# Moving the FFN-bias staging tiles from the small-constants overlay into the overlay under `res`

A Trainium2 kernel in raw Bass, reviewed for correctness before it was run.

## The reference

~~~python
import numpy as np
import jax
import jax.numpy as jnp
def _softmax(x, axis=-1):
    return jax.nn.softmax(x, axis=axis)
def _gelu(x):
    return jax.nn.gelu(x, approximate=True)
def _silu(x):
    return jax.nn.silu(x)
def _sigmoid(x):
    return jax.nn.sigmoid(x)
def _layernorm(x, axis=-1, eps=1e-05):
    m = jnp.mean(x, axis=axis, keepdims=True)
    v = jnp.var(x, axis=axis, keepdims=True)
    return (x - m) / jnp.sqrt(v + eps)
def _scatter_add(tgt, idx, src, axis=0):
    return tgt.at[idx].add(src)
def _segment_sum(src, seg, n):
    return jax.ops.segment_sum(src, seg, n)
kernel_name = 'mk_adaln_ffn_d1_seqx_r4_8bed85'
def setup_inputs(seed: int=0):
    np.random.seed(seed)
    _w = jnp.asarray
    def _rec_inputs():
        import jax
        import jax.numpy as jnp
        _rk = jax.random.key(seed)
        x = -0.000125 + 0.9999 * jax.random.normal(jax.random.fold_in(_rk, 1), (64, 64, 1024), jnp.float32)
        _lenS = 64 - jax.random.randint(jax.random.fold_in(_rk, 7), (64,), 0, max(1, 64 // 4) + 1, jnp.int32)
        _lenS2 = 64 - jax.random.randint(jax.random.fold_in(_rk, 8), (64,), 0, max(1, 64 // 4) + 1, jnp.int32)
        cond_128 = 0.0061147 + 1.02565 * jax.random.normal(jax.random.fold_in(_rk, 11), (64, 128), jnp.float32)
        fside_S_0 = -0.022604 + 0.987366 * jax.random.normal(jax.random.fold_in(_rk, 12), (64,), jnp.float32)
        return (x, cond_128, fside_S_0)
    x, cond_128, fside_S_0 = _rec_inputs()
    def _L0_cond_setup():
        import jax, jax.numpy as jnp
        import numpy as np
        from jax import lax
        N, C_IN, L = (32, 64, 1024)
        C_OUT, K, GROUPS = (64, 9, 4)
        C_DIM, PAD, STRIDE = (128, 4, 1)
        key = jax.random.key(seed)
        k1, k2, k3, k4, k5 = jax.random.split(key, 5)
        x = jax.random.normal(k1, (N, C_IN, L), dtype=jnp.float32)
        c = jax.random.normal(k2, (N, C_DIM), dtype=jnp.float32)
        weight = jax.random.normal(k3, (C_OUT, C_IN // GROUPS, K), dtype=jnp.float32)
        c_weight = jax.random.normal(k4, (C_OUT, C_DIM), dtype=jnp.float32)
        bias = jax.random.normal(k5, (C_OUT,), dtype=jnp.float32)
        return {'x': x, 'c': c, 'weight': weight, 'c_weight': c_weight, 'bias': bias}
    _L0_cond_all = _L0_cond_setup()
    _L0_cond_in = {k: v for k, v in _L0_cond_all.items() if k in ('weight', 'c_weight')}
    del _L0_cond_all
    def _L0_ffn_setup():
        import jax, jax.numpy as jnp
        import numpy as np
        B, T, D_IN, D_OUT = (8, 512, 1024, 1024)
        N_LORAS, RANK = (16, 32)
        SCALING = 1.0
        key = jax.random.key(seed)
        ks = jax.random.split(key, 8)
        std = 1.0 / D_IN ** 0.5
        x = jax.random.normal(ks[0], (B, T, D_IN), dtype=jnp.float32)
        idx = jax.random.randint(ks[1], (B,), 0, N_LORAS)
        gate = jax.nn.one_hot(idx, N_LORAS, dtype=jnp.float32)
        kernel = jax.random.normal(ks[2], (D_IN, D_OUT), dtype=jnp.float32) * std
        bias = jnp.zeros((D_OUT,), dtype=jnp.float32)
        lora_A = jax.random.normal(ks[3], (N_LORAS, RANK, D_IN), dtype=jnp.float32) * std
        lora_B = jax.random.normal(ks[4], (N_LORAS, D_OUT, RANK), dtype=jnp.float32) * 0.01
        lora_A_shared = jax.random.normal(ks[5], (RANK, D_IN), dtype=jnp.float32) * std
        lora_B_shared = jax.random.normal(ks[6], (D_OUT, RANK), dtype=jnp.float32) * 0.01
        return {'x': x, 'gate': gate, 'kernel': kernel, 'bias': bias, 'lora_A': lora_A, 'lora_B': lora_B, 'lora_A_shared': lora_A_shared, 'lora_B_shared': lora_B_shared}
    _L0_ffn_all = _L0_ffn_setup()
    _L0_ffn_in = {k: v for k, v in _L0_ffn_all.items() if k in ('gate', 'kernel', 'bias', 'lora_A', 'lora_B', 'lora_A_shared', 'lora_B_shared')}
    del _L0_ffn_all
    return {'x': x, 'cond_128': cond_128, 'fside_S_0': fside_S_0, 'L0_cond_weight': _L0_cond_in['weight'], 'L0_cond_c_weight': _L0_cond_in['c_weight'], 'L0_ffn_gate': _L0_ffn_in['gate'], 'L0_ffn_kernel': _L0_ffn_in['kernel'], 'L0_ffn_bias': _L0_ffn_in['bias'], 'L0_ffn_lora_A': _L0_ffn_in['lora_A'], 'L0_ffn_lora_B': _L0_ffn_in['lora_B'], 'L0_ffn_lora_A_shared': _L0_ffn_in['lora_A_shared'], 'L0_ffn_lora_B_shared': _L0_ffn_in['lora_B_shared']}
def reference(x, cond_128, fside_S_0, L0_cond_weight, L0_cond_c_weight, L0_ffn_gate, L0_ffn_kernel, L0_ffn_bias, L0_ffn_lora_A, L0_ffn_lora_B, L0_ffn_lora_A_shared, L0_ffn_lora_B_shared):
    import jax
    import jax.numpy as jnp
    def _L0_cond_ref(x, c, weight, c_weight, bias):
        import jax, jax.numpy as jnp
        import numpy as np
        from jax import lax
        N, C_IN, L = (32, 64, 1024)
        C_OUT, K, GROUPS = (64, 9, 4)
        C_DIM, PAD, STRIDE = (128, 4, 1)
        out = lax.conv_general_dilated(x, weight, window_strides=(STRIDE,), padding=[(PAD, PAD)], dimension_numbers=('NCH', 'OIH', 'NCH'), feature_group_count=GROUPS)
        ctx = jnp.einsum('nd,od->no', c, c_weight)
        out = out + ctx[:, :, None] + bias[None, :, None]
        return out
    def _L0_ffn_ref(x, gate, kernel, bias, lora_A, lora_B, lora_A_shared, lora_B_shared):
        import jax, jax.numpy as jnp
        import numpy as np
        B, T, D_IN, D_OUT = (8, 512, 1024, 1024)
        N_LORAS, RANK = (16, 32)
        SCALING = 1.0
        base_out = jnp.matmul(x, kernel) + bias
        b = gate.shape[0]
        x_flat = x.reshape(b, -1, x.shape[-1])
        A_eff = jnp.einsum('bn,nri->bri', gate, lora_A)
        B_eff = jnp.einsum('bn,nor->bor', gate, lora_B)
        Ax = jnp.einsum('bri,bti->btr', A_eff, x_flat)
        delta_flat = jnp.einsum('bor,btr->bto', B_eff, Ax)
        Ax_s = jnp.einsum('ri,bti->btr', lora_A_shared, x_flat)
        delta_flat = delta_flat + jnp.einsum('or,btr->bto', lora_B_shared, Ax_s)
        delta = delta_flat.reshape(x.shape[:-1] + (kernel.shape[-1],))
        return base_out + (SCALING * delta).astype(base_out.dtype)
    x = x + _L0_ffn_ref(_L0_cond_ref(x, cond_128, L0_cond_weight, L0_cond_c_weight, fside_S_0), L0_ffn_gate, L0_ffn_kernel, L0_ffn_bias, L0_ffn_lora_A, L0_ffn_lora_B, L0_ffn_lora_A_shared, L0_ffn_lora_B_shared)
    return x
_drawn_inputs = setup_inputs
def setup_inputs(seed=0):
    import zlib
    import numpy as np
    out = dict(_drawn_inputs(seed))
    spreads = {'L0_ffn_bias': (0.0, 0.8)}
    factors = {}
    for name, (base, spread) in spreads.items():
        noise = np.random.default_rng([zlib.crc32(name.encode()), seed]).standard_normal(out[name].shape)
        drawn = base * np.exp(spread * noise) if base else spread * noise
        out[name] = jnp.asarray(drawn.astype(out[name].dtype))
    for name, factor in factors.items():
        out[name] = (out[name] * factor).astype(out[name].dtype)
    return out
~~~

## The kernel before

This version failed with a data race:

~~~text
RaceCondition: Single-core race (core 0)
WRITE(b_cur) without proper synchronization with prior op READ(bias_hi) that updates bias_put to 16, but this WRITE only waited on bias_put >= 0. Both are SDMA packets (numbered per (queue, engine) ring, over the whole run, in the order their producers registered them): prior is packets on HWDGE queue of SP (qSPDynamicHW) engines 0,1,2,3,4,5,6,7,8,9,10,11,12,13,14,15 (#23 on engine 0); current is packets on HWDGE queue of SP (qSPDynamicHW) engines 0,1,2,3,4,5,6,7,8,9,10,11,12,13,14,15 (#27 on engine 0): the two DMAs spray these bytes over their engines differently (or the simulator does not kn [cut]
Prior Instruction I-77 :  SP DMACopy wait:S[bias_split]>=2 out=[dt.float32@b_cur_set+98304:[[1024, 1], [64, 16], [1, 64]]] in=[dt.float32@bias_hi_set:[[64, 16], [1, 1], [1, 64]]] queue=qSPDynamicHW mode=Copy oob_is_err=True cce_op=AluOpType.bypass single_packet=False ant_dge_precooked=False  update:S[bias_put]+=16
Current Instruction I-85 :  SP DMACopy wait:S[be_lod]>=1 out=[dt.float32@b_cur_set:[[1024, 32], [1, 512]]] in=[dt.float32@be_hi_set:[[2048, 32], [1, 512]]] queue=qSPDynamicHW mode=Copy oob_is_err=True cce_op=AluOpType.bypass single_packet=False ant_dge_precooked=False  update:S[b_first]+=16
~~~

Parts that the change does not touch are left out, as marked.

~~~python
import numpy as np
import concourse.bass as bass
from concourse import mybir
from contextlib import ExitStack
F32 = mybir.dt.float32
F32R = mybir.dt.float32r
ALU = mybir.AluOpType
ACT = mybir.ActivationFunctionType
AX = mybir.AxisListType
P = 128
NS, C, L = 64, 64, 1024
D = 1024
G, CG, TAPS = 4, 16, 9
CD = 128
NL, R = 16, 32
NB = 8
SB = NS // NB
J = 8
CH, CL = 4, 4
MB = L // J + 1
HALO = TAPS // 2
KC = 8
R8, RQ = 8, R // 8
STACK = 3 * R
ROWS = STACK + 2
PAD = J - 1
WIN = 2 * J
XM = [0, 17, 33, 49, 66, 82, 98, 114, MB]
XC = len(XM) - 1
XH = 4
XSPLIT = XM[XH]
XLOAD = XSPLIT * J - HALO
FIRST = ((0, 0), (1, 0), (0, 1), (1, 1))
ORDER = ((0, 0), (0, 1), (1, 0), (1, 1))
CT = 4
def adaln_ffn(nc, x, cond, cond_bias, conv_w, cond_w, gate, kern, bias,
              lora_a, lora_b, lora_as, lora_bs, out):
    b_scratch = nc.dram_tensor("b_scratch", [2, NB, R, D], F32, kind="Internal").ap()
    x_v = x.rearrange("n (g ch cl) l -> ch (n g) cl l", g=G, ch=CH)
    x_t = x.rearrange("n (g co) l -> g n co l", g=G)
    out_t = out.rearrange("n (g co) l -> g n co l", g=G)
    kern_v = kern.rearrange("(ma mm jh jl) d -> ma jh mm (jl d)", ma=4, mm=32, jh=4)
    la_v = lora_a.rearrange("n (r q) l -> (n r) q l", q=RQ)
    lb_v = lora_b.rearrange("n (o8 ol) r -> (n o8) (ol r)", o8=R8)
    bias_v = bias.rearrange("(o8 oh ol) -> oh o8 ol", o8=R8, oh=2)
    ctx = ExitStack()
    with ctx:
        def sb(name, shape, dt=F32):
            return ctx.enter_context(nc.sbuf_tensor(name, shape, dt))
        def ps(name, shape):
            return ctx.enter_context(nc.psum_tensor(name, shape, F32))
        def sem(name):
            return ctx.enter_context(nc.semaphore(name))
        def early(*specs):
            with ExitStack() as own:
                return [own.enter_context(nc.sbuf_tensor(*s)) for s in specs]
        w_hi = sb("w_hi", [P, KC, D], F32R)
        w_raw, = early(("w_raw", [P, KC, D], F32))
        w_lo = sb("w_lo", [P, KC, D], F32R)
        y_hi0, y_lo0 = sb("y_hi0", [P, 2, KC, P], F32R), sb("y_lo0", [P, 2, KC, P], F32R)
        z_all, as_rep, bs_rep = early(("z_all", [C, WIN, CG, J], F32), ("as_rep", [P, L], F32),
                                      ("bs_rep", [P, R, R], F32))
        y_hi1, y_lo1 = sb("y_hi1", [P, 2, KC, P], F32R), sb("y_lo1", [P, 2, KC, P], F32R)
        _, be_raw = early(("res_front", [P, 2, D], F32), ("be_raw", [P, RQ, 512], F32))
        _, be_lo = early(("res_front2", [P, 2, D], F32), ("be_lo", [P, RQ, 512], F32R))
        bs_t, _, as_st, bs_st = early(("bs_t", [P, D], F32), ("res_mid", [P, D], F32),
                                      ("as_st", [P, KC, P], F32R), ("bs_st", [P, D], F32R))
        res = sb("res", [P, G, D])
        la, = early(("la", [P, RQ, L], F32))
        be_hi = sb("be_hi", [P, RQ, 512], F32R)
        ax_st, ax_sum = sb("ax_st", [P, 2 * P], F32R), sb("ax_sum", [R, 2 * P])
        a_cur = sb("a_cur", [P, KC, 2, R], F32R)
        sb("front_rest", [P, D])
        lb, = early(("lb", [P, 2, 2048], F32))
        x_in = sb("x_in", [P, CL, L + 2 * HALO])
        x_tr = sb("x_tr", [P, MB, SB, G])
        x_hi, x_lo = sb("x_hi", [P, 2, MB, SB], F32R), sb("x_lo", [P, 2, MB, SB], F32R)
        t_hi, t_lo = sb("t_hi", [P, G, WIN, CG], F32R), sb("t_lo", [P, G, WIN, CG], F32R)
        y_add, y_stage = sb("y_add", [P, 2, 512]), sb("y_stage", [P, 2, 512])
        (w_pad, cond_nat, cw_nat, cond_t, cw_rep, cbias, bias_rep, ones, gate_nat, gate_rep, diag,
         bias_nat, bias_hi, bias_lo) = early(
            ("w_pad", [C, CG, PAD + TAPS + PAD], F32), ("cond_nat", [NS, CD], F32), ("cw_nat", [C, CD], F32),
            ("cond_t", [CD, NS], F32), ("cw_rep", [P, G, J, CG], F32), ("cbias", [1, C], F32),
            ("bias_rep", [1, G, J, CG], F32), ("ones", [1, NS], F32), ("gate_nat", [NB, NL], F32),
            ("gate_rep", [NB, NL, R8], F32), ("diag", [P, R8], F32),
            ("bias_nat", [16, 64], F32), ("bias_hi", [16, 64], F32R), ("bias_lo", [16, 64], F32R))
        a_eff = sb("a_eff", [P, NB, KC, R])
        b_cur = sb("b_cur", [P, D], F32R)
        ctx_all = sb("ctx_all", [P, G, NS])
        ident = sb("ident", [P, P])
        gmix = sb("gmix", [P, NB, R8])
        y_hi, y_lo = (y_hi0, y_hi1), (y_lo0, y_lo1)
        main = [ps(f"main{i}", [P, D]) for i in range(2)]
        conv = [ps(f"conv{i}", [P, 512]) for i in range(2)]
        spare = ps("spare", [P, 512])
        rank = ps("rank", [P, 512])
        ident_ready, halo_zero, pad_zero = sem("ident_ready"), sem("halo_zero"), sem("pad_zero")
        cw_in, cond_in, cbias_in, gate_in = sem("cw_in"), sem("cond_in"), sem("cbias_in"), sem("gate_in")
        as_in, bs_in, bias_in, bias_put = sem("as_in"), sem("bs_in"), sem("bias_in"), sem("bias_put")
        x_first = [sem(f"x_first{i}") for i in range(2)]
        kern_in = [sem(f"kern_in{ma}") for ma in range(4)]
        la_in, lb_in = [sem(f"la_in{q}") for q in range(RQ)], sem("lb_in")
        z_done, t_tr, thi_done, tlo_done = sem("z_done"), sem("t_tr"), sem("thi_done"), sem("tlo_done")
        cond_tr, cond_cp, cwrep_done, biasrep_done = sem("cond_tr"), sem("cond_cp"), sem("cwrep_done"), sem("biasrep_done")
        ctx_mm, ctx_done = sem("ctx_mm"), sem("ctx_done")
        gate_cp, gate_tr, diag_done, gmix_done = sem("gate_cp"), sem("gate_tr"), sem("diag_done"), sem("gmix_done")
        bs_turned, bs_hi, bs_lo = sem("bs_turned"), sem("bs_hi"), sem("bs_lo")
        as_hi, as_lo = sem("as_hi"), sem("as_lo")
        bias_split, ones_put = sem("bias_split"), sem("ones_put")
        w_mm, w_sum, whi_done, wlo_done = sem("w_mm"), sem("w_sum"), sem("whi_done"), sem("wlo_done")
        a_mm, a_done, b_mm, b_turned = sem("a_mm"), sem("a_done"), sem("b_mm"), sem("b_turned")
        be_hid, be_lod, be_out, b_first = sem("be_hid"), sem("be_lod"), sem("be_out"), sem("b_first")
        x0_hi, x0_lo, x0_pool, y0_lo = sem("x0_hi"), sem("x0_lo"), sem("x0_pool"), sem("y0_lo")
        x_loaded, xt_done, xhi_done, xlo_done = sem("x_loaded"), sem("xt_done"), sem("xhi_done"), sem("xlo_done")
        conv_ready, conv_free = sem("conv_ready"), sem("conv_free")
        y_turned, yhi_done, ylo_done = sem("y_turned"), sem("yhi_done"), sem("ylo_done")
        ahi_done, acur_done, b_loaded = sem("ahi_done"), sem("acur_done"), sem("b_loaded")
        ax_ready, ax_half, ax_summed = sem("ax_ready"), sem("ax_half"), sem("ax_summed")
        axhi_done, axlo_done = sem("axhi_done"), sem("axlo_done")
        tile_done, main_free = sem("tile_done"), sem("main_free")
        res_in = [sem(f"res_in{g}") for g in range(G)]
        stored = [sem(f"stored{g}") for g in range(G)]
        block = ctx.enter_context(nc.Block())
        def y_part(y, h, t, mh):
            return y[h][:, t, 4 * mh:4 * mh + 4, :].rearrange("p k s -> p (k s)")
        def x_part(t, half):
            m0, m1 = ((0, XSPLIT), (XSPLIT, MB))[half]
            return t[:, m0:m1, :]
        def b_half(n):
            return b_cur[0:ROWS, :].rearrange("p (oh o8 ol) -> p o8 oh ol", oh=2, o8=R8)[:, 4 * n:4 * n + 4]
        def ordered(t, jl):
            return t.rearrange("p (q l) (h m) -> p q l h m", l=2, h=4)[:, :, jl]
        def natural(t, jl):
            return t.rearrange("p (q m h l) -> p q h m l", m=32, h=4, l=2)[:, :, :, :, jl]
        def w_bank(m):
            return (spare, rank)[m % 2][:, :]
        def a_out(q):
            return conv[q % 2][:, :].rearrange("p (b k m) -> p b k m", b=2, m=32)
        def load_first(eng, half, chs):
            at, end = ((0, XLOAD), (XLOAD, L))[half]
            for ch in chs:
                eng.dma_start(x_in[ch * 32:(ch + 1) * 32, :, HALO + at:HALO + end],
                              x_v[ch, 0:32, :, at:end]).then_inc(x_first[half], 16)
        def load_w(eng, ma, jhs):
            for jh in jhs:
                eng.dma_start(w_raw[jh * 32:(jh + 1) * 32, 2 * ma:2 * ma + 2, :].rearrange("m j d -> m (j d)"),
                              kern_v[ma, jh]).then_inc(kern_in[ma], 16)
        def load_shared(eng, q):
            eng.dma_start(as_rep[q * R:(q + 1) * R, :], lora_as).then_inc(as_in, 16)
            eng.dma_start(bs_rep[q * R:(q + 1) * R, :, :], lora_bs.rearrange("(p o) r -> p o r", p=R)).then_inc(bs_in, 16)
        @block.sync
        def _(sp):
            load_first(sp, 0, (0, 1))
            load_shared(sp, 0)
            load_shared(sp, 1)
            load_first(sp, 1, (0, 1))
            for oh in range(2):
                sp.dma_start(bias_nat[oh * 8:(oh + 1) * 8, :], bias_v[oh]).then_inc(bias_in, 16)
            for ma in range(4):
                load_w(sp, ma, (0, 1))
            for q in range(RQ):
                sp.dma_start(la[:, q, :], la_v[:, q, :]).then_inc(la_in[q], 16)
            sp.wait_ge(xt_done, XC)
            sp.dma_start(lb[:, :, :].rearrange("p h f -> p (h f)"), lb_v).then_inc(lb_in, 16)
            sp.wait_ge(bias_split, 2)
            for i, t in enumerate((bias_hi, bias_lo)):
                sp.dma_start(b_cur[STACK + i:STACK + i + 1, :].bitcast(F32), t[:, :].bitcast(F32)).then_inc(bias_put, 16)
            def load_res(b, g):
                sp.dma_start(res[:, g, :], x_t[g, bass.ds(b * SB, SB)]).then_inc(res_in[g], 16)
            def load_x(b):
                for ch in range(CH):
                    sp.dma_start(x_in[ch * 32:(ch + 1) * 32, :, HALO:HALO + L],
                                 x_v[ch, bass.ds(b * 32, 32)]).then_inc(x_loaded, 16)
            def load_b(b):
                for q, part in enumerate((0, 1, 0)):
                    sp.dma_start(b_cur[q * R:(q + 1) * R, :].bitcast(F32).rearrange("r (a d) -> r a d", a=1),
                                 b_scratch[part, bass.ds(b, 1), :, :].rearrange("a r d -> r a d")).then_inc(b_loaded, 16)
            def store(b, g):
                sp.wait_ge(main_free, b * G + (g + 1))
                put(b, g)
            def put(b, g):
                sp.dma_start(out_t[g, bass.ds(b * SB, SB)], res[:, g, :]).then_inc(stored[g], 16)
            sp.wait_ge(bs_hi, 1)
            sp.wait_ge(bs_lo, 1)
            load_res(0, 0)
            load_res(0, 1)
            sp.wait_ge(be_hid, 1)
            sp.wait_ge(be_lod, 1)
            for oh in range(2):
                for q, part in enumerate((be_hi, be_lo, be_hi)):
                    sp.dma_start(b_cur[q * R:(q + 1) * R, oh * 512:(oh + 1) * 512].bitcast(F32),
                                 part[oh * 64:oh * 64 + R, 0, :].bitcast(F32)).then_inc(b_first, 16)
            sp.wait_ge(b_mm, RQ)
            sp.wait_ge(halo_zero, 4)
            load_x(1)
            sp.wait_ge(be_hid, RQ)
            sp.wait_ge(be_lod, RQ)
            for i, part in enumerate((be_hi, be_lo)):
                for oh in range(2):
                    for bq in range(2):
                        row = oh * 64 + bq * R
                        sp.dma_start(b_scratch[i, bq * 4:(bq + 1) * 4, :, oh * 512:(oh + 1) * 512].rearrange("b r d -> r b d"),
                                     part[row:row + R, :, :].bitcast(F32)).then_inc(be_out, 16)
            sp.wait_ge(b_first, 96)
            sp.wait_ge(be_out, 128)
            load_res(0, 2)
            load_res(0, 3)
            def turns(b, more_x=True, more_res=True):
                sp.wait_ge(main_free, b * G + 1)
                if not (isinstance(b, int) and b == 0):
                    sp.wait_ge(stored[3], b * 16)
                    load_res(b, 3)
                put(b, 0)
                if more_x:
                    sp.wait_ge(xt_done, (b + 2) * XC)
                    load_x(b + 2)
                store(b, 1)
                if more_res:
                    sp.wait_ge(stored[0], (b + 1) * 16)
                    load_res(b + 1, 0)
                store(b, 2)
                if more_res:
                    sp.wait_ge(stored[1], (b + 1) * 16)
                    load_res(b + 1, 1)
            def begin(b):
                sp.wait_ge(tile_done, b * G)
                load_b(b)
                store(b - 1, 3)
                sp.wait_ge(stored[2], b * 16)
                load_res(b, 2)
            turns(0)
            with sp.Fori(1, NB - 2) as b:
                begin(b)
                turns(b)
            begin(NB - 2)
            turns(NB - 2, more_x=False)
            begin(NB - 1)
            turns(NB - 1, more_x=False, more_res=False)
            for h in range(2):
                sp.wait_ge(main_free, NB * G + h)
                half = slice(h * 512, (h + 1) * 512)
                sp.dma_start(out_t[G - 1, (NB - 1) * SB:NB * SB, :, half], res[:, G - 1, half]).then_inc(stored[G - 1], 16)
            for g in range(G):
                sp.wait_ge(stored[g], 16 * (NB + (g == G - 1)))
        @block.gpsimd
        def _(pool):
            nc.gpsimd.memset(ident[:, :], 0.0).then_inc(ident_ready, 1)
            pool.wait_ge(ident_ready, 1)
            nc.gpsimd.affine_select(out=ident[:, :], in_=ident[:, :], compare_op=ALU.not_equal, fill=1.0,
                                    base=0, pattern=[[-1, P]], channel_multiplier=1).then_inc(ident_ready, 1)
            nc.gpsimd.memset(ones[:, :], 1.0).then_inc(biasrep_done, 1)
            pool.wait_ge(cbias_in, 16)
            nc.gpsimd.tensor_copy(bias_rep[:, :, :, :], cbias[:, :].rearrange("a (g c) -> a g c", g=G)
                                  .unsqueeze(2).broadcast_to([1, G, J, CG])).then_inc(biasrep_done, 1)
            for half in range(2):
                if half == 1:
                    pool.wait_ge(as_lo, 2)
                    pool.wait_ge(bs_lo, 1)
                pool.wait_ge(x0_hi, 2 * half + 2)
                nc.gpsimd.tensor_tensor(x_part(x_lo[:, 1], half), x_part(x_tr[:, :, :, 1], half),
                                        x_part(x_hi[:, 1], half).bitcast(F32), ALU.subtract).then_inc(x0_pool, 1)
                if half == 0:
                    pool.wait_ge(x0_pool, 1)
                    for jl in range(2):
                        pool.wait_ge(as_hi, jl + 1)
                        nc.gpsimd.tensor_tensor(ordered(as_st[2 * R:STACK], jl), natural(as_rep[2 * R:STACK, :], jl),
                                                ordered(as_st[2 * R:STACK], jl).bitcast(F32), ALU.subtract).then_inc(as_lo, 1)
                    pool.wait_ge(bs_hi, 1)
                    nc.gpsimd.tensor_tensor(bs_st[R:2 * R, :], bs_t[R:2 * R, :], bs_st[R:2 * R, :].bitcast(F32),
                                            ALU.subtract).then_inc(bs_lo, 1)
            def x_low(u, h, t, count=1):
                pool.wait_ge(xhi_done, u * 2 + (t + 1))
                nc.gpsimd.tensor_tensor(x_lo[:, t], x_tr[:, :, :, 2 * h + t], x_hi[:, t].bitcast(F32),
                                        ALU.subtract).then_inc(xlo_done, count)
            def y_low(u, h, i, order=ORDER):
                t, mh = order[i]
                pool.wait_ge(yhi_done, u * CT + (i + 1))
                nc.gpsimd.tensor_tensor(y_part(y_lo, h, t, mh), y_stage[:, i % 2, :],
                                        y_part(y_hi, h, t, mh).bitcast(F32), ALU.subtract).then_inc(ylo_done, 1)
            def w_low(k):
                pool.wait_ge(whi_done, k + 1)
                nc.gpsimd.tensor_tensor(w_lo[:, k, :], w_raw[:, k, :], w_hi[:, k, :].bitcast(F32),
                                        ALU.subtract).then_inc(wlo_done, 1)
            def a_low(b):
                pool.wait_ge(ahi_done, b + 1)
                nc.gpsimd.tensor_tensor(
# ... lines 287 to 292 left out
            pool.wait_ge(bias_split, 1)
            nc.gpsimd.tensor_tensor(bias_lo[:, :], bias_nat[:, :], bias_hi[:, :].bitcast(F32),
                                    ALU.subtract).then_inc(bias_split, 1)
            x_low(1, 1, 0, count=3)
# ... lines 297 to 329 left out
        def _(act):
            act.dma_start(w_pad[:, :, PAD:PAD + TAPS], conv_w).then_inc(cw_in, 16)
            act.dma_start(cond_nat[:, :], cond).then_inc(cond_in, 16)
            act.dma_start(cw_nat[:, :], cond_w).then_inc(cond_in, 16)
            load_first(act, 0, (2, 3))
            act.dma_start(cbias[:, :], cond_bias.rearrange("(a c) -> a c", a=1)).then_inc(cbias_in, 16)
            act.dma_start(gate_nat[:, :], gate).then_inc(gate_in, 16)
            load_shared(act, 2)
            load_first(act, 1, (2, 3))
            act.wait_ge(cond_tr, 1)
            nc.scalar.activation(cond_t[:, :], rank[:, 0:NS], ACT.Copy).then_inc(cond_cp, 1)
            for w in range(2):
                act.wait_ge(t_tr, w + 1)
# ... lines 343 to 345 left out
            act.wait_ge(gate_in, 16)
            nc.scalar.activation(gate_rep[:, :, :], gate_nat[:, :].unsqueeze(2).broadcast_to([NB, NL, R8]),
                                 ACT.Copy).then_inc(gate_cp, 1)
            for ma in range(4):
                load_w(act, ma, (2, 3))
            for half in range(2):
# ... lines 352 to 354 left out
                if half == 0:
                    act.wait_ge(as_in, 48)
                    for jl in range(2):
                        nc.scalar.activation(ordered(as_st[0:STACK], jl), natural(as_rep[0:STACK, :], jl),
                                             ACT.Copy).then_inc(as_hi, 1)
                    act.wait_ge(bs_turned, 1)
                    nc.scalar.activation(bs_st[0:STACK, :], bs_t[0:STACK, :], ACT.Copy).then_inc(bs_hi, 1)
            def y_high(u, h, i, order=ORDER):
                t, mh = order[i]
# ... lines 364 to 391 left out
            act.wait_ge(bias_in, 32)
            nc.scalar.activation(bias_hi[:, :], bias_nat[:, :], ACT.Copy).then_inc(bias_split, 1)
            w_high(2)
            w_high(3)
# ... lines 396 to 432 left out
        def _(dve):
            nc.vector.memset(w_pad[:, :, 0:PAD], 0.0).then_inc(pad_zero, 1)
            nc.vector.memset(w_pad[:, :, PAD + TAPS:], 0.0).then_inc(pad_zero, 1)
            nc.vector.memset(x_in[:, :, 0:HALO], 0.0).then_inc(halo_zero, 1)
            nc.vector.memset(x_in[:, :, HALO + L:], 0.0).then_inc(halo_zero, 1)
            dve.wait_ge(ident_ready, 2)
            nc.vector.tensor_reduce(diag[:, :], ident[:, :].rearrange("p (n r) -> p r n", r=R8), AX.X, ALU.add).then_inc(diag_done, 1)
            dve.wait_ge(pad_zero, 2)
            dve.wait_ge(cw_in, 16)
            wide = PAD + TAPS + PAD
            nc.vector.tensor_copy(z_all[:, :, :, :], bass.AP(w_pad[:, :, :].tensor, 0, [[CG * wide, C], [1, WIN], [wide, CG], [1, J]])
                                  ).then_inc(z_done, 1)
            dve.wait_ge(cond_cp, 1)
            nc.vector.tensor_copy(cw_rep[:, :, :, :], rank[:, NS:NS + C].rearrange("p (g c) -> p g c", g=G)
                                  .unsqueeze(2).broadcast_to([P, G, J, CG])).then_inc(cwrep_done, 1)
            def t_low(w):
# ... lines 449 to 498 left out
            def a_turn(q):
                dve.wait_ge(a_mm, q + 1)
                nc.vector.transpose(a_eff[:, :, :, q * R8:(q + 1) * R8].rearrange("p (h b) k r -> p h k b r", h=2),
                                    a_out(q)).then_inc(a_done, 1)
            def b_turn(s):
                dve.wait_ge(b_mm, s + 1)
                nc.vector.transpose(
                    be_raw[:, :, :].rearrange("p b (o i) -> p i b o", o=R8)[:, s * 16:(s + 1) * 16],
                    conv[s % 2][:, :].rearrange("p (i r) -> p i r", r=R)).then_inc(b_turned, 1)
            dve.wait_ge(halo_zero, 2)
# ... lines 509 to 516 left out
            dve.wait_ge(bs_in, 48)
            nc.vector.transpose(bs_t[0:STACK, :].rearrange("r (p o) -> r o p", p=R), bs_rep[0:STACK, :, :]).then_inc(bs_turned, 1)
            dve.wait_ge(diag_done, 1)
            dve.wait_ge(gate_tr, 1)
            nc.vector.tensor_tensor(gmix[:, :, :], diag[:, :].unsqueeze(1).broadcast_to([P, NB, R8]),
                                    spare[:, 0:NB].unsqueeze(2).broadcast_to([P, NB, R8]), ALU.mult).then_inc(gmix_done, 1)
            dve.wait_ge(ctx_done, 1)
            dve.wait_ge(x_first[1], 64)
# ... lines 525 to 602 left out
        def _(pe):
# ... lines 604 to 612 left out
            pe.wait_ge(cond_in, 32)
            nc.tensor.transpose(rank[:, 0:NS], cond_nat[:, :], ident[0:NS, 0:NS])
            nc.tensor.transpose(rank[:, NS:NS + C], cw_nat[:, :], ident[0:C, 0:C]).then_inc(cond_tr, 1)
            pe.wait_ge(cond_cp, 1)
            pe.wait_ge(cwrep_done, 1)
            pe.wait_ge(biasrep_done, 2)
            for g in range(G):
                cols = rank[:, 256 + g * NS:256 + (g + 1) * NS]
                mm(cols, cw_rep[:, g, :, :].rearrange("p j c -> p (j c)"), cond_t[:, :], start=True, stop=False)
                last = mm(cols, bias_rep[:, g, :, :].rearrange("a j c -> a (j c)"), ones[:, :], start=False, stop=True)
            last.then_inc(ctx_mm, 1)
            def convolve(b, h, i, order=ORDER, first=False):
# ... lines 625 to 641 left out
            def merge(m):
# ... lines 643 to 647 left out
                else:
                    pe.wait_ge(w_sum, m - 1)
                mm(w_bank(m), as_st[0:STACK, m // 2, :], bs_st[0:STACK, (m % 2) * 512:(m % 2 + 1) * 512],
                   start=True, stop=True).then_inc(w_mm, 1)
            def mix_a(q):
# ... lines 653 to 664 left out
            def mix_b(s):
# ... lines 666 to 670 left out
                for oh in range(2):
                    last = mm(conv[s % 2][oh * 64:(oh + 1) * 64, :], gmix[:, :, :].rearrange("p b r -> p (b r)"),
                              lb[:, oh, s * 512:(s + 1) * 512].rearrange("p (i r q) -> p i q r", r=R8, q=RQ),
                              start=True, stop=True)
                last.then_inc(b_mm, 1)
# ... lines 676 to 695 left out
            pe.wait_ge(gate_cp, 1)
            mm(spare[:, 0:NB], gate_rep[:, :, :].rearrange("b n r -> b (n r)"), ident[0:NB, 0:NB],
               start=True, stop=True).then_inc(gate_tr, 1)
            convolve(0, 0, 1, FIRST, first=True)
# ... lines 700 to 796 left out
_INS = ['x', 'cond_128', 'fside_S_0', 'L0_cond_weight', 'L0_cond_c_weight', 'L0_ffn_gate', 'L0_ffn_kernel',
        'L0_ffn_bias', 'L0_ffn_lora_A', 'L0_ffn_lora_B', 'L0_ffn_lora_A_shared', 'L0_ffn_lora_B_shared']
def kernel(**inputs):
# ... lines 800 to 803 left out
    for name in _INS:
        a = np.ascontiguousarray(inputs[name])
        arrays[f"in_{name}"] = a
        args.append(nc.dram_tensor(f"in_{name}", a.shape, mybir.dt.from_np(a.dtype), kind="ExternalInput").ap())
    args.append(nc.dram_tensor("out", (NS, C, L), F32, kind="ExternalOutput").ap())
# ... lines 809 to 812 left out
~~~

## The change

The bias staging tiles `bias_nat`, `bias_hi` and `bias_lo` used to lie in a temporary overlay whose tail ran under `b_cur`, so the first fill of `b_cur` collided with the DMAs that read them. The change places them in the otherwise unused gap between `bs_t` and `as_st`, and shrinks the filler `res_mid` by 192 floats so that every later offset stays put. The small-constants overlay then fits wholly under `a_eff`, and `b_cur` shares no bytes with the bias sources.

~~~diff
--- before.py
+++ after.py
@@ -62,9 +62,11 @@
                                       ("bs_rep", [P, R, R], F32))
         y_hi1, y_lo1 = sb("y_hi1", [P, 2, KC, P], F32R), sb("y_lo1", [P, 2, KC, P], F32R)
         _, be_raw = early(("res_front", [P, 2, D], F32), ("be_raw", [P, RQ, 512], F32))
         _, be_lo = early(("res_front2", [P, 2, D], F32), ("be_lo", [P, RQ, 512], F32R))
-        bs_t, _, as_st, bs_st = early(("bs_t", [P, D], F32), ("res_mid", [P, D], F32),
+        bs_t, bias_nat, bias_hi, bias_lo, _, as_st, bs_st = early(
+            ("bs_t", [P, D], F32), ("bias_nat", [16, 64], F32), ("bias_hi", [16, 64], F32R),
+            ("bias_lo", [16, 64], F32R), ("res_mid", [P, D - 192], F32),
                                       ("as_st", [P, KC, P], F32R), ("bs_st", [P, D], F32R))
         res = sb("res", [P, G, D])
         la, = early(("la", [P, RQ, L], F32))
         be_hi = sb("be_hi", [P, RQ, 512], F32R)
@@ -76,15 +78,13 @@
         x_tr = sb("x_tr", [P, MB, SB, G])
         x_hi, x_lo = sb("x_hi", [P, 2, MB, SB], F32R), sb("x_lo", [P, 2, MB, SB], F32R)
         t_hi, t_lo = sb("t_hi", [P, G, WIN, CG], F32R), sb("t_lo", [P, G, WIN, CG], F32R)
         y_add, y_stage = sb("y_add", [P, 2, 512]), sb("y_stage", [P, 2, 512])
-        (w_pad, cond_nat, cw_nat, cond_t, cw_rep, cbias, bias_rep, ones, gate_nat, gate_rep, diag,
-         bias_nat, bias_hi, bias_lo) = early(
+        (w_pad, cond_nat, cw_nat, cond_t, cw_rep, cbias, bias_rep, ones, gate_nat, gate_rep, diag) = early(
             ("w_pad", [C, CG, PAD + TAPS + PAD], F32), ("cond_nat", [NS, CD], F32), ("cw_nat", [C, CD], F32),
             ("cond_t", [CD, NS], F32), ("cw_rep", [P, G, J, CG], F32), ("cbias", [1, C], F32),
             ("bias_rep", [1, G, J, CG], F32), ("ones", [1, NS], F32), ("gate_nat", [NB, NL], F32),
-            ("gate_rep", [NB, NL, R8], F32), ("diag", [P, R8], F32),
-            ("bias_nat", [16, 64], F32), ("bias_hi", [16, 64], F32R), ("bias_lo", [16, 64], F32R))
+            ("gate_rep", [NB, NL, R8], F32), ("diag", [P, R8], F32))
         a_eff = sb("a_eff", [P, NB, KC, R])
         b_cur = sb("b_cur", [P, D], F32R)
         ctx_all = sb("ctx_all", [P, G, NS])
         ident = sb("ident", [P, P])
~~~

## The check

The check is the build for the chip, then a run in the instruction-level simulator with its race detector on. The run must end, and the outputs must be finite and agree with the reference within bounds. The ways it can end:

A. it passes
B. a data race: two accesses to the same memory (SBUF, PSUM or DRAM) that nothing orders, a PSUM bank conflict among them
C. a semaphore race: a wait that different increments can meet, or an increment or clear that is not ordered with a wait and can change what the wait sees
D. deadlock or hang: instructions wait on each other for ever, whether the build finds the cycle, the simulator stops, or the run times out
E. NaN or inf turns up in an output or on the way
F. wrong values: finite, but they differ from the reference by more than the check allows
G. a read of memory that was never written or still holds another tile's data, or an access out of bounds
H. the build refuses the kernel: no space, an operand or instruction that the hardware rules do not allow, or a check of the builder such as low-precision accumulation
I. the chip stops the program with an error

## The review, before the run

**Old conflict.** Without the bias tiles, the small overlay holds 1472+512+512+256+2048+256+2048+256+64+512+32 = 7968 bytes per partition. `a_eff` takes 8·8·32·4 = 8192. Nothing in the overlay reaches `b_cur` any more, so the reported pair (`bias_hi` read against the `b_cur` write) is gone.

**New addresses.** Counting from `w_hi` at 0:
- `w_lo` ends at 65536, `y_hi0`/`y_lo0` at 81920, and `y_hi1`/`y_lo1` at 98304.
- The changed overlay starts at 98304: `bs_t` to 102400, `bias_nat` to 102656, `bias_hi` to 102912, `bias_lo` to 103168, `res_mid` (832 floats) to 106496.
- `as_st` and `bs_st` keep their places up to 114688.
- There are seven specs for seven names, so the unpacking is right.

`res = sb("res", [P, G, D])` also starts at 98304 and lives on. So `res[:, 0, :]` is the `bs_t` bytes, and `res[:, 1, :]` is 102400..106496, which holds all three bias tiles on partitions 0 to 15.

**Who reads and writes `res[:, 1]` early.**
- SP loads `bias_nat` (`bias_in`). ScalarE writes `bias_hi` after `act.wait_ge(bias_in, 32)`. GpSimd writes `bias_lo` after `pool.wait_ge(bias_split, 1)`.
- SP waits `bias_split` >= 2, then issues two DMAs that read `bias_hi` and `bias_lo`, with `.then_inc(bias_put, 16)`. These steps are ordered.
- SP then runs `sp.wait_ge(bs_hi, 1)`, `sp.wait_ge(bs_lo, 1)`, `load_res(0, 0)`, `load_res(0, 1)`. The last writes `res[:, 1, :]`, over `bias_hi` and `bias_lo`.

Nothing between the two bias DMAs and `load_res(0, 1)` waits on `bias_put`. The whole SP block is shown and never waits on it. `bs_hi` and `bs_lo` come from the `bs_st` split on ScalarE and GpSimd. They free `bs_t` for `load_res(0, 0)` and say nothing about a DMA that SP itself has just issued. `bias_split` >= 2 proves that the tiles were written, not that they were read.

**Does the shared SP queue order them?** The Trainium skill's "DMA: Bandwidth & Descriptors" page says that nothing orders DMAs across the 16 engines, and that reads finish in order only within one engine's queue.
- The bias DMA has 16 as its slowest dimension on both sides, so it puts one partition on each of 16 engines. The earlier message lists engines 0 to 15.
- `load_res` goes from an (8, 16, 1024) source into 128 partitions. By that page's rule k = 8, so partitions 0 to 15 all fall on engine 0. Were it spread over 16 engines, each would still hold 8 partitions.
- Partition 1 of `bias_hi` is therefore read by engine 1 and overwritten by engine 0.

This is the same pattern as before: a DMA read of `bias_hi`, then a later SP DMA write over it with `bias_put >= 0`. The new write even comes earlier in SP's program, before the `b_first` transfers. `bias_lo` has the same exposure.

**Checked and safe.**
- `bias_nat`'s load at the start: no other early tile uses 102400..106496.
- GpSimd's read of `bias_nat` is ordered before `load_res(0, 1)` by `bias_split` >= 2.
- `as_st`, `bs_st`, `be_raw` and `be_lo` offsets are unchanged, as are `res[:, 2]` and `res[:, 3]`.
- Semaphore counts and wait order are unchanged. The earlier run got past these SP waits to the `b_first` DMAs, so no new deadlock is expected.
- Dtypes, shapes and SBUF size are unchanged apart from the smaller overlay, and numerics are untouched.

The place that deserves least trust is `load_res(0, 1)` after the two `bias_put` DMAs. A `sp.wait_ge(bias_put, 32)` before it would close the pair.

Chances: A 3%, B 94%, C 0.5%, D 0.5%, E 0.3%, F 0.7%, G 0.5%, H 0.4%, I 0.1%.

Forecast: B

## The result

The version failed with a data race.

~~~text
RaceCondition: Single-core race (core 0)
WRITE(res) without proper synchronization with prior op READ(bias_hi) that updates bias_put to 16, but this WRITE only waited on bias_put >= 0. Both are SDMA packets (numbered per (queue, engine) ring, over the whole run, in the order their producers registered them): prior is packets on HWDGE queue of SP (qSPDynamicHW) engines 0,1,2,3,4,5,6,7,8,9,10,11,12,13,14,15 (#23 on engine 0); current is packets on HWDGE queue of SP (qSPDynamicHW) engines 0,1,2,3,4,5,6,7 (#26 on engine 0): the two DMAs spray these bytes over their engines differently (or the simulator does not know which engine moves wh [cut]
Prior Instruction I-77 :  SP DMACopy wait:S[bias_split]>=2 out=[dt.float32@b_cur_set+98304:[[1024, 1], [64, 16], [1, 64]]] in=[dt.float32@bias_hi_set:[[64, 16], [1, 1], [1, 64]]] queue=qSPDynamicHW mode=Copy oob_is_err=True cce_op=AluOpType.bypass single_packet=False ant_dge_precooked=False  update:S[bias_put]+=16
Current Instruction I-82 :  SP DMACopy out=[dt.float32@res_set+1024:[[4096, 128], [1, 1], [1, 1024]]] in=[dt.float32@in_x_set+16384:[[65536, 8], [1024, 16], [1, 1024]]] queue=qSPDynamicHW mode=Copy oob_is_err=True cce_op=AluOpType.bypass single_packet=False ant_dge_precooked=False  update:S[res_in1]+=16
~~~

## The repair

A later version passed the same check. Against the failing version:

~~~diff
--- before.py
+++ after.py
@@ -177,18 +177,19 @@
                                  b_scratch[part, bass.ds(b, 1), :, :].rearrange("a r d -> r a d")).then_inc(b_loaded, 16)
             def store(b, g):
                 sp.wait_ge(main_free, b * G + (g + 1))
                 put(b, g)
             def put(b, g):
                 sp.dma_start(out_t[g, bass.ds(b * SB, SB)], res[:, g, :]).then_inc(stored[g], 16)
             sp.wait_ge(bs_hi, 1)
             sp.wait_ge(bs_lo, 1)
             load_res(0, 0)
+            sp.wait_ge(bias_put, 32)
             load_res(0, 1)
             sp.wait_ge(be_hid, 1)
             sp.wait_ge(be_lod, 1)
             for oh in range(2):
                 for q, part in enumerate((be_hi, be_lo, be_hi)):
                     sp.dma_start(b_cur[q * R:(q + 1) * R, oh * 512:(oh + 1) * 512].bitcast(F32),
                                  part[oh * 64:oh * 64 + R, 0, :].bitcast(F32)).then_inc(b_first, 16)
             sp.wait_ge(b_mm, RQ)
             sp.wait_ge(halo_zero, 4)
~~~

## Why

**What the move did.** The tool's first message named the first fill of `b_cur`. The change took `bias_hi` and `bias_lo` out of that region and put them between `bs_t` and `res_mid`. That overlay begins at the address where `res = sb("res", [P, G, D])` begins.

In floats from the start of `res`, the layout per partition is:
- `bs_t`: 0 to 1024
- `bias_nat`: 1024 to 1088
- `bias_hi`: 1088 to 1152
- `bias_lo`: 1152 to 1216

`res[:, 1, :]` is floats 1024 to 2048. The message shows the writer as `out=[dt.float32@res_set+1024:[[4096, 128], [1, 1], [1, 1024]]]`. This is `load_res(0, 1)`, and it covers both bias tiles on partitions 0 to 15.

**The order on SP.** After `sp.wait_ge(bias_split, 2)`, SP issues the two DMAs that read `bias_hi` and `bias_lo` and add 16 each to `bias_put`. It then runs `sp.wait_ge(bs_hi, 1)`, `sp.wait_ge(bs_lo, 1)`, `load_res(0, 0)` and `load_res(0, 1)`. On engine 0 the ring numbers agree: `bias_hi` is #23, so `bias_lo` is #24, `load_res(0, 0)` is #25 and `load_res(0, 1)` is #26.

None of these waits covers the bias reads.
- `bias_split` >= 2 says that the tiles were written.
- `bs_hi` and `bs_lo` free `bs_t`, which `load_res(0, 0)` overwrites. Their increments stand earlier in the ScalarE and GpSimd programs than the `bias_split` increments. They are therefore already met when SP reaches them and hold nothing back.

Hence "only waited on bias_put >= 0".

**Why the shared queue does not help.** The bias DMA runs on engines 0 to 15, with 16 rows as its slowest dimension, so one row per engine. `load_res(0, 1)` runs only on engines 0 to 7: its source begins `[65536, 8]`, and 8 is the largest count up to 16 that divides both 8 and 128. The rows that engines 8 to 15 read must therefore be overwritten by some other engine. Ring order says nothing across engines.

**The repair.** One line is new: `sp.wait_ge(bias_put, 32)` before `load_res(0, 1)`.
- In the code as printed, the two bias DMAs in the SP block are all that increment `bias_put`, 16 each. A count of 32 therefore means that both have completed and so have finished reading.
- A wait for 16 would not do, because increments of the two DMAs can mix.
- The line stands after `load_res(0, 0)`, which touches only floats 0 to 1024 and has no conflict with the bias tiles.

It is the only difference from the failing version, and that version passed, so the wait removed the fault. It is a real ordering, because SP does not issue the overwriting DMA until the reads are done.

**What is unrelated.** The narrower `res_mid` keeps `as_st` and `bs_st` at their old offsets. The smaller constants overlay, 7968 bytes under the 8192 of `a_eff`, does clear the old `b_cur` overlap. The move changed which write collides with the bias reads and left the missing wait as it was.

The same wait before the `b_first` transfers in the original layout would order the pair that was first reported; that was not run.

**Not settled.** The message is cut, and only the first race is reported. That `bias_lo` was exposed as well follows from the layout and was not reported by a run.

## On a chip

It could do harm: if an engine lags, values of `x` replace the bias before it is copied to rows 96 and 97 of `b_cur`, which `load_b` does not refill, so outputs would be finite and wrong. This rests on the code and on the Trainium skill's "DMA: Bandwidth & Descriptors", by which nothing orders DMAs across the 16 engines. How often it would happen is not shown; `load_res(0, 0)` lies between the two on engines 0 to 7.

## The review in hindsight

The review was right on both the case and the pair. The deciding step was to recompute the overlay offsets, see that `res[:, 1, :]` holds the bias tiles, and then look for a wait: "Nothing between the two bias DMAs and `load_res(0, 1)` waits on `bias_put`." It also proposed the line that the later version contains.

One step was looser than it reads. "By that page's rule k = 8, so partitions 0 to 15 all fall on engine 0" does not follow from the rule for k, which gives the number of engines and not which partitions each one serves. The message confirms k = 8 but not that assignment.

The firmer argument needs only the engine counts: sixteen engines each read one row and eight engines write, so at least eight rows are written by an engine that did not read them.

The review could also have noted that `bs_hi` and `bs_lo` are already met once `bias_split` reaches 2, so those waits give no delay at all.

## What to carry to other kernels

When a race is answered by moving a buffer, list every later tenant of the new address and check the buffer's last reader against each of them; here the missing wait followed the buffer to an earlier write. Take a DMA's read of its source as over once its completion semaphore has the full count, and remember that a semaphore that shows the source was written does not show it was read. Two DMAs issued from one engine are not ordered by that alone; here their shapes spread the bytes over the SDMA engines differently. If several DMAs share one semaphore, wait for the sum of their increments.
